# A change to a kernel

A Trainium2 kernel in raw Bass. Each change is traced through the code before it is run; then its result is given, and at the end why.

## The inputs

From the reference program:

~~~python
kernel_name = 'mk_dlrm_tower_d1_rec_r8_52bc2c'
~~~

The reference program's inputs, by name, type and shape:

~~~text
dense_ctx: float32 [2048, 16]
ids: int32 [2048, 32]
tbl_0: float32 [1250, 64]
tbl_1: float32 [1000, 64]
tbl_2: float32 [125000, 64]
tbl_3: float32 [1000, 64]
tbl_4: float32 [125000, 64]
tbl_5: float32 [1250, 64]
tbl_6: float32 [12500, 64]
tbl_7: float32 [125000, 64]
tbl_8: float32 [1000, 64]
tbl_9: float32 [1250, 64]
tbl_10: float32 [1250, 64]
tbl_11: float32 [12500, 64]
tbl_12: float32 [12500, 64]
tbl_13: float32 [1000, 64]
tbl_14: float32 [1250, 64]
tbl_15: float32 [12500, 64]
tbl_16: float32 [12500, 64]
tbl_17: float32 [1000, 64]
tbl_18: float32 [1000, 64]
tbl_19: float32 [12500, 64]
tbl_20: float32 [12500, 64]
tbl_21: float32 [1000, 64]
tbl_22: float32 [12500, 64]
tbl_23: float32 [1000, 64]
tbl_24: float32 [1250, 64]
tbl_25: float32 [1000, 64]
tbl_26: float32 [1250, 64]
tbl_27: float32 [1250, 64]
tbl_28: float32 [1000, 64]
tbl_29: float32 [1250, 64]
tbl_30: float32 [1000, 64]
tbl_31: float32 [1000, 64]
W_top1: float32 [544, 512]
b_top1: float32 [512]
W_top2: float32 [512, 256]
b_top2: float32 [256]
W_top3: float32 [256, 1]
L0_rec_kernels: float32 [496, 64, 64]
~~~

## The kernel

This version passes the check below.

~~~python
from contextlib import ExitStack
import concourse.bass as bass
from concourse import mybir
ALU = mybir.AluOpType
ACT = mybir.ActivationFunctionType
F32 = mybir.dt.float32
F32R = mybir.dt.float32r
I32 = mybir.dt.int32
P = 128
FEATURES = 32
D = 64
BATCH = 2048
DENSE = 16
H1 = 512
H2 = 256
CHUNK = 512
CHUNKS = BATCH // CHUNK
TILES = CHUNK // P
ROWS = FEATURES // 2
UNITS = [(m, a) for m in range(ROWS) for a in range(m + 1)]
NU = len(UNITS)
NB = NU // 2
LEFT = FEATURES - 1
KGROUPS = sum(2 * m + 1 for m in range(ROWS))
KBLOCK = 4
KBLOCKS = KGROUPS // KBLOCK
KCOLS = KBLOCK * P
KSLOTS = 4
GSLOTS = 4
XSLOTS = 4
TSLOTS = 3
PSLOTS = 4
ZGROUPS = 64
ZBANKS = -(-2 * NU // ZGROUPS)
Z_LAST_ROWS = 2 * (2 * NU % ZGROUPS) // 4
PAIR_PAD = 32
def unit_at(m, a):
    return m * (m + 1) // 2 + a
def k_groups(u):
    m, a = UNITS[u]
    return [m * m + 2 * a] if a == m else [m * m + 2 * a, m * m + 2 * a + 1]
K_LAST_UNIT = [next(u for u in range(NU) if KBLOCK * b + KBLOCK - 1 in k_groups(u)) for b in range(KBLOCKS)]
MLP_STEPS = ("h1 first", "h1 second", "h2", "y")
MLP_AT = {0: "h1 first", 2: "h1 second", 6: "h2", 9: "y"}
def chunk_order(first):
    order = [("turn", 0)] if first else [("turn", 0), ("turn", 1)]
    for u, (m, a) in enumerate(UNITS):
        if first:
            turn = m + 1 if a == max(0, m - 3) else ROWS
        else:
            turn = m + 2 if a == 0 else ROWS
            if u in MLP_AT:
                order.append(("mlp", MLP_AT[u]))
        if turn < ROWS:
            order.append(("turn", turn))
        order.append(("unit", u))
        if u % 2 == 1 and u >= 3:
            order.append(("sum", (u - 3) // 2))
    return order + [("sum", NB - 1), ("dense", 0)]
def psum_slots(first):
    users = [e for e in chunk_order(first) if e[0] in ("unit", "mlp")]
    return {e: (n % TSLOTS, users[n - TSLOTS] if n >= TSLOTS else None) for n, e in enumerate(users)}
K_SPLIT_AT = {}
for _b in range(KSLOTS, KBLOCKS):
    K_SPLIT_AT.setdefault(K_LAST_UNIT[_b - KSLOTS] + 1, []).append(_b)
def wait(eng, sem, c, per_chunk, n):
    if isinstance(c, int) and c * per_chunk + n <= 0:
        return
    eng.wait_ge(sem, c * per_chunk + n)
def program(nc, ids, dense, tables, kg, w1, w2, columns, y):
    ctx = ExitStack()
    with ctx:
        def sb(name, shape, dt=F32):
            return ctx.enter_context(nc.sbuf_tensor(name, shape, dt))
        def sem(name):
            return ctx.enter_context(nc.semaphore(name))
        x_hi = sb("x_hi", [P, LEFT, CHUNK], F32R)
        x_lo = sb("x_lo", [P, LEFT, CHUNK], F32R)
        x_pair = sb("x_pair", [P, XSLOTS, CHUNK])
        x_rows = sb("x_rows", [P, GSLOTS, TILES, 2 * D])
        k_ring = sb("k_ring", [P, KSLOTS, KCOLS], F32R)
        product = sb("product", [P, PSLOTS, 2, CHUNK])
        w1_sb = sb("w1_sb", [P, ZBANKS, H1])
        w2_sb = sb("w2_sb", [P, H1 // P, H2])
        columns_sb = sb("columns_sb", [P, H1 // P + 2 * (H2 // P)])
        b1_sb, b2_sb, w3_sb = columns_sb[:, 0:4], columns_sb[:, 4:6], columns_sb[:, 6:8]
        z_sb = sb("z_sb", [P, ZBANKS, CHUNK])
        h1_sb = sb("h1_sb", [P, H1 // P, CHUNK])
        h2_sb = sb("h2_sb", [P, H2 // P, CHUNK])
        ident = sb("ident", [P, P])
        selector = sb("selector", [P, 62])
        ids_sb = sb("ids_sb", [P, FEATURES * TILES], I32)
        dense_sb = sb("dense_sb", [P, TILES, PAIR_PAD])
        k_raw = h1_sb
        y_sb = h1_sb[0:1, 0, :]
        ps_t = ctx.enter_context(nc.psum_tensor("ps_t", [P, 2 * TSLOTS, CHUNK], F32))
        ps_z = ctx.enter_context(nc.psum_tensor("ps_z", [P, CHUNK], F32))
        ps_x = ctx.enter_context(nc.psum_tensor("ps_x", [P, CHUNK], F32))
        k_store = nc.dram_tensor("k_store", (P, KGROUPS * P), F32, kind="Internal").ap()
        weights_in = sem("weights_in")
        ones_set = sem("ones_set")
        consts_set = sem("consts_set")
        selector_set = sem("selector_set")
        ids_in = sem("ids_in")
        dense_in = sem("dense_in")
        gathered = [sem(f"gathered{s}") for s in range(GSLOTS)]
        may_gather = sem("may_gather")
        turned = sem("turned")
        hi_ready = sem("hi_ready")
        lo_ready = sem("lo_ready")
        x_ready = sem("x_ready")
        pair_ready = sem("pair_ready")
        k_raw_in = [sem(f"k_raw_in{s}") for s in range(KSLOTS)]
        k_hi_ready = sem("k_hi_ready")
        k_split = sem("k_split")
        k_stored = [sem(f"k_stored{s}") for s in range(KSLOTS)]
        k_loaded = [sem(f"k_loaded{s}") for s in range(KSLOTS)]
        t_ready = sem("t_ready")
        product_ready = sem("product_ready")
        sums_done = sem("sums_done")
        dense_free = sem("dense_free")
        z_copied = sem("z_copied")
        h1_summed = sem("h1_summed")
        h1_ready = sem("h1_ready")
        h2_summed = sem("h2_summed")
        h2_ready = sem("h2_ready")
        y_summed = sem("y_summed")
        y_ready = sem("y_ready")
        y_stored = sem("y_stored")
        WEIGHTS = 3 * 16
        block = ctx.enter_context(nc.Block())
        @block.sync
        def _(sp):
            for b in range(KBLOCKS + 2):
                if b < KBLOCKS:
                    if b >= KSLOTS:
                        sp.wait_ge(k_split, b - KSLOTS + 1)
                    for half in range(2):
                        sp.dma_start(k_raw[half * D:half * D + D, b % KSLOTS, :],
                                     kg[:, b * KCOLS:(b + 1) * KCOLS]).then_inc(k_raw_in[b % KSLOTS], 16)
                if b == 1:
                    sp.dma_start(w1_sb[:], w1.rearrange("(k p) n -> p k n", p=P)).then_inc(weights_in, 16)
                    sp.dma_start(w2_sb[:], w2.rearrange("(k p) n -> p k n", p=P)).then_inc(weights_in, 16)
                    sp.dma_start(columns_sb[:], columns).then_inc(weights_in, 16)
                if b >= 2:
                    o = b - 2
                    sp.wait_ge(k_split, o + 1)
                    sp.dma_start(k_store[:, o * KCOLS:(o + 1) * KCOLS],
                                 k_ring[:, o % KSLOTS, :].bitcast(F32)).then_inc(k_stored[o % KSLOTS], 16)
            for s in range(KSLOTS):
                sp.wait_ge(k_stored[s], 16 * (KBLOCKS // KSLOTS))
            with sp.Fori(1, CHUNKS) as c:
                for b in range(KBLOCKS):
                    if b < KSLOTS:
                        wait(sp, t_ready, c - 1, NU, K_LAST_UNIT[KBLOCKS + b - KSLOTS] + 1)
                    else:
                        wait(sp, t_ready, c, NU, K_LAST_UNIT[b - KSLOTS] + 1)
                    sp.dma_start(k_ring[:, b % KSLOTS, :].bitcast(F32),
                                 k_store[:, b * KCOLS:(b + 1) * KCOLS]).then_inc(k_loaded[b % KSLOTS], 16)
        @block.gpsimd
        def _(pool):
            nc.gpsimd.memset(ident[:], 1.0).then_inc(ones_set, 1)
            pool.wait_ge(ones_set, 1)
            nc.gpsimd.affine_select(out=ident[:], in_=ident[:], compare_op=ALU.is_equal, fill=0.0, base=0,
                                    pattern=[[-1, P]], channel_multiplier=1).then_inc(consts_set, 1)
            pool.wait_ge(consts_set, 1)
            with pool.Fori(0, CHUNKS) as c:
                pool.dma_start(ids_sb[:], ids[bass.ds(c * P, P), :]).then_inc(ids_in, 16)
                pool.wait_ge(ids_in, c * 16 + 16)
                pool.sem_inc(may_gather, 1)
                for m in range(ROWS):
                    if m >= GSLOTS:
                        pool.wait_ge(turned, c * ROWS + m - GSLOTS + 1)
                        pool.sem_inc(may_gather, 1)
                    for f in (2 * m, 2 * m + 1):
                        for t in range(TILES):
                            n = f * TILES + t
                            at = (f % 2) * D
                            nc.gpsimd.indirect_dma_start(
                                x_rows[:, m % GSLOTS, t, at:at + D], None, tables[f],
                                bass.IndirectOffsetOnAxis(ap=ids_sb[:, n:n + 1], axis=0),
                            ).then_inc(gathered[m % GSLOTS], 16)
                pool.wait_ge(dense_free, c + 1)
                pool.dma_start(dense_sb[:, :, Z_LAST_ROWS:Z_LAST_ROWS + DENSE],
                               dense[bass.ds(c * P, P), :].rearrange("p (t k) -> p t k", k=DENSE),
                               ).then_inc(dense_in, 16)
                pool.wait_ge(turned, c * ROWS + ROWS)
        def chunk_tensor(pe, c, first):
            slots = psum_slots(first)
            def turn(m):
                uses = ROWS // GSLOTS
                wait(pe, gathered[m % GSLOTS], c, 32 * TILES * uses, 32 * TILES * (m // GSLOTS + 1))
                wait(pe, pair_ready, c, ROWS, m)
                for t in range(TILES):
                    ins = pe.transpose(ps_x[:, t * P:(t + 1) * P], x_rows[:, m % GSLOTS, t, :], ident[:])
                ins.then_inc(turned, 1)
            def slot_free(user):
                slot, before = slots[user]
                if before is None:
                    wait(pe, product_ready, c, NU, 0)
                elif before[0] == "unit":
                    wait(pe, product_ready, c, NU, before[1] + 1)
                elif before[1] == "h1 first":
                    wait(pe, h1_ready, c, H1 // P, 2 - H1 // P)
                elif before[1] == "h1 second":
                    wait(pe, h1_ready, c, H1 // P, 0)
                elif before[1] == "h2":
                    wait(pe, h2_ready, c, H2 // P, 0)
                else:
                    wait(pe, y_ready, c, 1, 0)
                return slot
            def stage1(u):
                m, a = UNITS[u]
                slot = slot_free(("unit", u))
                if a == m:
                    wait(pe, x_ready, c, LEFT, 2 * m + 1)
                elif a == m - 1:
                    wait(pe, x_ready, c, LEFT, 2 * m)
                for g, k in enumerate(k_groups(u)):
                    b, at = divmod(k, KBLOCK)
                    if at == 0:
                        if first:
                            pe.wait_ge(k_split, b + 1)
                        else:
                            wait(pe, k_loaded[b % KSLOTS], c - 1, 16 * (KBLOCKS // KSLOTS),
                                 16 * (b // KSLOTS + 1))
                    weights = k_ring[:, b % KSLOTS, at * P:(at + 1) * P]
                    bank = ps_t[:, 2 * slot + g, :]
                    pe.matmul(bank, weights, x_hi[:, 2 * a + g, :], start=True, stop=False)
                    ins = pe.matmul(bank, weights, x_lo[:, 2 * a + g, :], start=False, stop=True)
                ins.then_inc(t_ready, 1)
            def stage2(n):
                wait(pe, product_ready, c, NU, 2 * n + 2)
                bank, at = divmod(4 * n, ZGROUPS)
                if at == 0:
                    wait(pe, z_copied, c, ZBANKS, bank)
                pair = at // 4
                for k in range(4):
                    u, g = 2 * n + k // 2, k % 2
                    m, a = UNITS[u]
                    moving = x_pair[:, m % XSLOTS, :] if a == m and g == 1 else product[:, u % PSLOTS, g, :]
                    ins = pe.matmul(ps_z[32 * k:32 * k + 32, :], selector[:, 30 - 2 * pair:62 - 2 * pair],
                                    moving, start=(pair == 0),
                                    stop=(pair == ZGROUPS // 4 - 1 or (n == NB - 1 and k > 0)))
                ins.then_inc(sums_done, 1)
            def add_dense():
                wait(pe, dense_in, c, 16, 16)
                for t in range(TILES):
                    ins = pe.matmul(ps_z[0:32, t * P:(t + 1) * P], dense_sb[:, t, :], ident[:],
                                    start=False, stop=(t == TILES - 1))
                ins.then_inc(dense_free, 1)
            for what, n in chunk_order(first):
                if what == "turn":
                    turn(n)
                elif what == "unit":
                    stage1(n)
                elif what == "sum":
                    stage2(n)
                elif what == "mlp":
                    mlp_tensor(pe, c - 1, n, slot_free((what, n)))
                else:
                    add_dense()
        def mlp_tensor(pe, c, step, slot):
            if step in ("h1 first", "h1 second"):
                for bank in range(2):
                    n = bank + 2 * (step == "h1 second")
                    for k in range(ZBANKS):
                        if n == 0:
                            wait(pe, z_copied, c, ZBANKS, k + 1)
                        ins = pe.matmul(ps_t[:, 2 * slot + bank, :], w1_sb[:, k, n * P:(n + 1) * P],
                                        z_sb[:, k, :], start=(k == 0), stop=(k == ZBANKS - 1))
                    ins.then_inc(h1_summed, 1)
            elif step == "h2":
                for n in range(H2 // P):
                    for k in range(H1 // P):
                        if n == 0:
                            wait(pe, h1_ready, c, H1 // P, k + 1)
                        ins = pe.matmul(ps_t[:, 2 * slot + n, :], w2_sb[:, k, n * P:(n + 1) * P],
                                        h1_sb[:, k, :], start=(k == 0), stop=(k == H1 // P - 1))
                    ins.then_inc(h2_summed, 1)
            else:
                for k in range(H2 // P):
                    wait(pe, h2_ready, c, H2 // P, k + 1)
                    ins = pe.matmul(ps_t[0:1, 2 * slot, :], w3_sb[:, k:k + 1], h2_sb[:, k, :],
                                    start=(k == 0), stop=(k == H2 // P - 1))
                ins.then_inc(y_summed, 1)
        @block.tensor
        def _(pe):
            pe.wait_ge(consts_set, 1)
            pe.wait_ge(selector_set, 3)
            chunk_tensor(pe, 0, True)
            pe.wait_ge(weights_in, WEIGHTS)
            with pe.Fori(1, CHUNKS) as c:
                chunk_tensor(pe, c, False)
            pe.wait_ge(product_ready, CHUNKS * NU)
            for slot, step in enumerate(MLP_STEPS):
                if slot >= TSLOTS:
                    pe.wait_ge(h1_ready, CHUNKS * (H1 // P))
                mlp_tensor(pe, CHUNKS - 1, step, slot % TSLOTS)
        def chunk_vector(dve, c, first):
            slots = psum_slots(first)
            def split_x(m):
                for f in range(2 * m, min(2 * m + 2, LEFT)):
                    lanes = slice((f % 2) * D, (f % 2) * D + D)
                    wait(dve, hi_ready, c, LEFT, f + 1)
                    dve.tensor_tensor(x_lo[lanes, f, :], x_pair[lanes, m % XSLOTS, :], x_hi[lanes, f, :],
                                      ALU.subtract).then_inc(lo_ready, 1)
            def split_k(b):
                dve.wait_ge(k_hi_ready, b + 1)
                dve.tensor_tensor(k_ring[D:P, b % KSLOTS, :], k_raw[D:P, b % KSLOTS, :],
                                  k_ring[D:P, b % KSLOTS, :], ALU.subtract).then_inc(k_split, 1)
            def multiply(u):
                m, a = UNITS[u]
                wait(dve, t_ready, c, NU, u + 1)
                if a == 0:
                    wait(dve, pair_ready, c, ROWS, m + 1)
                if u >= PSLOTS:
                    wait(dve, sums_done, c, NB, (u - PSLOTS) // 2 + 1)
                elif u == 0 and not first:
                    wait(dve, sums_done, c, NB, 0)
                slot = 2 * slots[("unit", u)][0]
                right = x_pair[:, m % XSLOTS, :]
                if a == m:
                    ins = dve.tensor_tensor(product[:, u % PSLOTS, 0, :], ps_t[:, slot, :], right, ALU.mult)
                else:
                    ins = dve.tensor_tensor(product[:, u % PSLOTS, :, :], ps_t[:, slot:slot + 2, :],
                                            x_pair[:, m % XSLOTS:m % XSLOTS + 1, :].to_broadcast([P, 2, CHUNK]),
                                            ALU.mult)
                ins.then_inc(product_ready, 1)
            if first:
                for b in range(KSLOTS):
                    split_k(b)
            turned_pairs = []
            for what, n in chunk_order(first):
                if what == "unit":
                    while turned_pairs and turned_pairs[0] <= UNITS[n][0]:
                        split_x(turned_pairs.pop(0))
                    multiply(n)
                if what in ("unit", "mlp"):
                    while turned_pairs:
                        split_x(turned_pairs.pop(0))
                if what == "turn":
                    turned_pairs.append(n)
                elif what == "unit" and first:
                    for b in K_SPLIT_AT.get(n, []):
                        split_k(b)
        @block.vector
        def _(dve):
            dve.memset(selector[:], 0.0).then_inc(selector_set, 1)
            dve.memset(dense_sb[:], 0.0).then_inc(dense_free, 1)
            dve.wait_ge(selector_set, 1)
            dve.memset(selector[0:D, 30:31], 1.0).then_inc(selector_set, 1)
            dve.memset(selector[D:P, 31:32], 1.0).then_inc(selector_set, 1)
            chunk_vector(dve, 0, True)
            with dve.Fori(1, CHUNKS) as c:
                chunk_vector(dve, c, False)
        def chunk_scalar(act, c, first):
            slots = psum_slots(first)
            def copy_x(m):
                wait(act, turned, c, ROWS, m + 1)
                if m >= XSLOTS:
                    last = unit_at(m - XSLOTS, m - XSLOTS)
                    wait(act, product_ready, c, NU, last + 1)
                    wait(act, sums_done, c, NB, last // 2 + 1)
                elif m == 0 and not first:
                    wait(act, product_ready, c, NU, 0)
                    wait(act, sums_done, c, NB, 0)
                pair = x_pair[:, m % XSLOTS, :]
                act.copy(pair, ps_x[:]).then_inc(pair_ready, 1)
                wait(act, pair_ready, c, ROWS, m + 1)
                features = range(2 * m, min(2 * m + 2, LEFT))
                own = [slice((f % 2) * D, (f % 2) * D + D) for f in features]
                other = [slice((1 - f % 2) * D, (1 - f % 2) * D + D) for f in features]
                for f, lanes in zip(features, own):
                    act.copy(x_hi[lanes, f, :], pair[lanes, :]).then_inc(hi_ready, 1)
                for f, lanes, far in zip(features, own, other):
                    act.copy(x_hi[far, f, :], pair[lanes, :])
                for f, lanes, far in zip(features, own, other):
                    wait(act, lo_ready, c, LEFT, f + 1)
                    act.copy(x_lo[far, f, :], x_lo[lanes, f, :]).then_inc(x_ready, 1)
            def round_k(b):
                wait(act, k_raw_in[b % KSLOTS], 0, 0, 32 * (b // KSLOTS + 1))
                if b >= KSLOTS:
                    act.wait_ge(t_ready, K_LAST_UNIT[b - KSLOTS] + 1)
                    act.wait_ge(k_stored[b % KSLOTS], 16 * (b // KSLOTS))
                act.copy(k_ring[:, b % KSLOTS, :], k_raw[:, b % KSLOTS, :]).then_inc(k_hi_ready, 1)
            def copy_z(k):
                if k < ZBANKS - 1:
                    wait(act, sums_done, c, NB, (k + 1) * ZGROUPS // 4)
                else:
                    wait(act, dense_free, c, 1, 2)
                act.copy(z_sb[:, k, :], ps_z[:]).then_inc(z_copied, 1)
            if first:
                for b in range(KSLOTS):
                    round_k(b)
            for what, n in chunk_order(first):
                if what == "turn":
                    copy_x(n)
                elif what == "unit" and first:
                    for b in K_SPLIT_AT.get(n, []):
                        round_k(b)
                elif what == "sum" and (n + 1) % (ZGROUPS // 4) == 0:
                    copy_z((n + 1) // (ZGROUPS // 4) - 1)
                elif what == "mlp":
                    mlp_scalar(act, c - 1, n, slots[(what, n)][0])
                elif what == "dense":
                    copy_z(ZBANKS - 1)
                    if not first:
                        wait(act, y_stored, c, 16, 0)
        def mlp_scalar(act, c, step, slot):
            if step in ("h1 first", "h1 second"):
                for bank in range(2):
                    n = bank + 2 * (step == "h1 second")
                    wait(act, h1_summed, c, H1 // P, n + 1)
                    act.activation(h1_sb[:, n, :], ps_t[:, 2 * slot + bank, :], ACT.Relu,
                                   bias=b1_sb[:, n:n + 1]).then_inc(h1_ready, 1)
            elif step == "h2":
                for n in range(H2 // P):
                    wait(act, h2_summed, c, H2 // P, n + 1)
                    act.activation(h2_sb[:, n, :], ps_t[:, 2 * slot + n, :], ACT.Relu,
                                   bias=b2_sb[:, n:n + 1]).then_inc(h2_ready, 1)
            else:
                wait(act, y_summed, c, 1, 1)
                act.copy(y_sb, ps_t[0:1, 2 * slot, :]).then_inc(y_ready, 1)
                wait(act, y_ready, c, 1, 1)
                act.dma_start(y[:, bass.ds(c * CHUNK, CHUNK)], y_sb).then_inc(y_stored, 16)
        @block.scalar
        def _(act):
            chunk_scalar(act, 0, True)
            act.wait_ge(weights_in, WEIGHTS)
            with act.Fori(1, CHUNKS) as c:
                chunk_scalar(act, c, False)
            for slot, step in enumerate(MLP_STEPS):
                mlp_scalar(act, CHUNKS - 1, step, slot % TSLOTS)
            act.wait_ge(y_stored, 16 * CHUNKS)
def pair_index(i, j):
    return i * (FEATURES - 1) - i * (i - 1) // 2 + j - i - 1
def kernel(**inputs):
    import numpy as np
    import concourse.bacc as bacc
    from concourse.bass_utils import run_bass_kernel_spmd
    k = np.asarray(inputs["L0_rec_kernels"])
    kg = np.zeros((D, KGROUPS, 2, D), k.dtype)
    w1 = np.asarray(inputs["W_top1"])
    w1_rows = np.zeros((ZBANKS * P, H1), w1.dtype)
    for u, (m, a) in enumerate(UNITS):
        for g in range(2):
            n = 2 * u + g
            row = (n // ZGROUPS) * P + (n % 4) * 32 + 2 * ((n % ZGROUPS) // 4)
            for half in range(2):
                i, j = 2 * a + g, 2 * m + half
                if a == m and g == 1:
                    w1_rows[row + half] = w1[j]
                elif i < j:
                    kg[:, k_groups(u)[g], half] = k[pair_index(i, j)]
                    w1_rows[row + half] = w1[FEATURES + pair_index(i, j)]
    dense_row = (ZBANKS - 1) * P + Z_LAST_ROWS
    w1_rows[dense_row:dense_row + DENSE] = w1[-DENSE:]
    ids = np.asarray(inputs["ids"]).reshape(CHUNKS, TILES, P, FEATURES).transpose(0, 2, 3, 1)
    dense = np.asarray(inputs["dense_ctx"]).reshape(CHUNKS, TILES, P, DENSE).transpose(0, 2, 1, 3)
    columns = np.concatenate([np.asarray(inputs[n]).reshape(-1, P) for n in ("b_top1", "b_top2", "W_top3")]).T
    arrays = {
        "ids": np.ascontiguousarray(ids).reshape(CHUNKS * P, FEATURES * TILES),
        "dense": np.ascontiguousarray(dense).reshape(CHUNKS * P, TILES * DENSE),
        "kg": kg.reshape(D, KGROUPS * P),
        "w1": w1_rows,
        "w2": np.asarray(inputs["W_top2"]),
        "columns": np.ascontiguousarray(columns),
    }
    for f in range(FEATURES):
        arrays[f"tbl_{f}"] = np.asarray(inputs[f"tbl_{f}"])
    nc = bacc.Bacc("TRN2", target_bir_lowering=False, num_devices=1)
    ap = {n: nc.dram_tensor(n, v.shape, mybir.dt.from_np(v.dtype), kind="ExternalInput").ap()
          for n, v in arrays.items()}
    y = nc.dram_tensor("y", (1, BATCH), F32, kind="ExternalOutput").ap()
    program(nc, ap["ids"], ap["dense"], [ap[f"tbl_{f}"] for f in range(FEATURES)], ap["kg"],
            ap["w1"], ap["w2"], ap["columns"], y)
    result = run_bass_kernel_spmd(nc, [arrays], core_ids=[0])
    return result.results[0]["y"].reshape(BATCH, 1)
~~~

## The check

Each version is built for the chip and then run in the instruction-level simulator with its race detector on. The run must end, and the outputs must be finite and agree with the reference within bounds. A version can fail by a data race, a semaphore race, a deadlock, NaN or inf, wrong values, a read of memory that it has not written, or a refusal by the build. The simulator fills memory that was never written with NaN and refuses most reads of bytes that still belong to an earlier tile.

## Change 1, to the kernel above

~~~diff
--- before.py
+++ after.py
@@ -63,6 +63,13 @@
 K_SPLIT_AT = {}
 for _b in range(KSLOTS, KBLOCKS):
     K_SPLIT_AT.setdefault(K_LAST_UNIT[_b - KSLOTS] + 1, []).append(_b)
+K_BY_POOL = tuple(b for b in range(24, 60) if b % 2)
+def wait_k_split(eng, k_split, k_split_by_pool, b):
+    by_pool = sum(other <= b for other in K_BY_POOL)
+    if b in K_BY_POOL:
+        eng.wait_ge(k_split_by_pool, by_pool)
+    else:
+        eng.wait_ge(k_split, b + 1 - by_pool)
 def wait(eng, sem, c, per_chunk, n):
     if isinstance(c, int) and c * per_chunk + n <= 0:
         return
@@ -113,6 +120,7 @@
         k_raw_in = [sem(f"k_raw_in{s}") for s in range(KSLOTS)]
         k_hi_ready = sem("k_hi_ready")
         k_split = sem("k_split")
+        k_split_by_pool = sem("k_split_by_pool")
         k_stored = [sem(f"k_stored{s}") for s in range(KSLOTS)]
         k_loaded = [sem(f"k_loaded{s}") for s in range(KSLOTS)]
         t_ready = sem("t_ready")
@@ -134,7 +142,7 @@
             for b in range(KBLOCKS + 2):
                 if b < KBLOCKS:
                     if b >= KSLOTS:
-                        sp.wait_ge(k_split, b - KSLOTS + 1)
+                        wait_k_split(sp, k_split, k_split_by_pool, b - KSLOTS)
                     for half in range(2):
                         sp.dma_start(k_raw[half * D:half * D + D, b % KSLOTS, :],
                                      kg[:, b * KCOLS:(b + 1) * KCOLS]).then_inc(k_raw_in[b % KSLOTS], 16)
@@ -144,7 +152,7 @@
                     sp.dma_start(columns_sb[:], columns).then_inc(weights_in, 16)
                 if b >= 2:
                     o = b - 2
-                    sp.wait_ge(k_split, o + 1)
+                    wait_k_split(sp, k_split, k_split_by_pool, o)
                     sp.dma_start(k_store[:, o * KCOLS:(o + 1) * KCOLS],
                                  k_ring[:, o % KSLOTS, :].bitcast(F32)).then_inc(k_stored[o % KSLOTS], 16)
             for s in range(KSLOTS):
@@ -157,6 +165,38 @@
                         wait(sp, t_ready, c, NU, K_LAST_UNIT[b - KSLOTS] + 1)
                     sp.dma_start(k_ring[:, b % KSLOTS, :].bitcast(F32),
                                  k_store[:, b * KCOLS:(b + 1) * KCOLS]).then_inc(k_loaded[b % KSLOTS], 16)
+        def chunk_pool(pool, c, first):
+            def gather(m):
+                if m >= GSLOTS:
+                    wait(pool, turned, c, ROWS, m - GSLOTS + 1)
+                pool.sem_inc(may_gather, 1)
+                for f in (2 * m, 2 * m + 1):
+                    for t in range(TILES):
+                        n = f * TILES + t
+                        at = (f % 2) * D
+                        nc.gpsimd.indirect_dma_start(
+                            x_rows[:, m % GSLOTS, t, at:at + D], None, tables[f],
+                            bass.IndirectOffsetOnAxis(ap=ids_sb[:, n:n + 1], axis=0),
+                        ).then_inc(gathered[m % GSLOTS], 16)
+            pool.dma_start(ids_sb[:], ids[bass.ds(c * P, P), :]).then_inc(ids_in, 16)
+            wait(pool, ids_in, c, 16, 16)
+            for m in range(GSLOTS):
+                gather(m)
+            for what, n in chunk_order(first):
+                if what == "turn" and n + GSLOTS < ROWS:
+                    gather(n + GSLOTS)
+                elif what == "unit" and first:
+                    for b in K_SPLIT_AT.get(n, []):
+                        if b in K_BY_POOL:
+                            pool.wait_ge(k_hi_ready, b + 1)
+                            nc.gpsimd.tensor_tensor(k_ring[D:P, b % KSLOTS, :], k_raw[D:P, b % KSLOTS, :],
+                                                    k_ring[D:P, b % KSLOTS, :], ALU.subtract,
+                                                    ).then_inc(k_split_by_pool, 1)
+            wait(pool, dense_free, c, 1, 1)
+            pool.dma_start(dense_sb[:, :, Z_LAST_ROWS:Z_LAST_ROWS + DENSE],
+                           dense[bass.ds(c * P, P), :].rearrange("p (t k) -> p t k", k=DENSE),
+                           ).then_inc(dense_in, 16)
+            wait(pool, turned, c, ROWS, ROWS)
         @block.gpsimd
         def _(pool):
             nc.gpsimd.memset(ident[:], 1.0).then_inc(ones_set, 1)
@@ -164,27 +204,9 @@
             nc.gpsimd.affine_select(out=ident[:], in_=ident[:], compare_op=ALU.is_equal, fill=0.0, base=0,
                                     pattern=[[-1, P]], channel_multiplier=1).then_inc(consts_set, 1)
             pool.wait_ge(consts_set, 1)
-            with pool.Fori(0, CHUNKS) as c:
-                pool.dma_start(ids_sb[:], ids[bass.ds(c * P, P), :]).then_inc(ids_in, 16)
-                pool.wait_ge(ids_in, c * 16 + 16)
-                pool.sem_inc(may_gather, 1)
-                for m in range(ROWS):
-                    if m >= GSLOTS:
-                        pool.wait_ge(turned, c * ROWS + m - GSLOTS + 1)
-                        pool.sem_inc(may_gather, 1)
-                    for f in (2 * m, 2 * m + 1):
-                        for t in range(TILES):
-                            n = f * TILES + t
-                            at = (f % 2) * D
-                            nc.gpsimd.indirect_dma_start(
-                                x_rows[:, m % GSLOTS, t, at:at + D], None, tables[f],
-                                bass.IndirectOffsetOnAxis(ap=ids_sb[:, n:n + 1], axis=0),
-                            ).then_inc(gathered[m % GSLOTS], 16)
-                pool.wait_ge(dense_free, c + 1)
-                pool.dma_start(dense_sb[:, :, Z_LAST_ROWS:Z_LAST_ROWS + DENSE],
-                               dense[bass.ds(c * P, P), :].rearrange("p (t k) -> p t k", k=DENSE),
-                               ).then_inc(dense_in, 16)
-                pool.wait_ge(turned, c * ROWS + ROWS)
+            chunk_pool(pool, 0, True)
+            with pool.Fori(1, CHUNKS) as c:
+                chunk_pool(pool, c, False)
         def chunk_tensor(pe, c, first):
             slots = psum_slots(first)
             def turn(m):
@@ -220,7 +242,7 @@
                     b, at = divmod(k, KBLOCK)
                     if at == 0:
                         if first:
-                            pe.wait_ge(k_split, b + 1)
+                            wait_k_split(pe, k_split, k_split_by_pool, b)
                         else:
                             wait(pe, k_loaded[b % KSLOTS], c - 1, 16 * (KBLOCKS // KSLOTS),
                                  16 * (b // KSLOTS + 1))
@@ -343,7 +365,8 @@
                     turned_pairs.append(n)
                 elif what == "unit" and first:
                     for b in K_SPLIT_AT.get(n, []):
-                        split_k(b)
+                        if b not in K_BY_POOL:
+                            split_k(b)
         @block.vector
         def _(dve):
             dve.memset(selector[:], 0.0).then_inc(selector_set, 1)
~~~

### Trace

1. Hunks in order.
 - New `K_BY_POOL` (odd blocks 25..59) and helper `wait_k_split`.
 - New semaphore `k_split_by_pool`.
 - SP: both `k_split` waits (the `k_raw` refill and the `k_store` store) become the helper.
 - New `chunk_pool(pool, c, first)`: ids load, gathers into `x_rows`, subtractions on `k_ring[D:P]`, dense load.
 - GpSimd body: `Fori(0, CHUNKS)` becomes one unrolled chunk plus `Fori(1, CHUNKS)`.
 - PE `stage1` uses the helper when `first`.
 - DVE skips `split_k(b)` for b in `K_BY_POOL`.

2. Counts. KGROUPS = 1+3+...+31 = 256, so KBLOCKS = 64. `range(24, 60)` with odd b gives 25, 27, ..., 59, which is 18 blocks, leaving 46 on DVE.
 - b=3: by_pool 0, `k_split >= 4`, as before.
 - b=24: by_pool 0, `k_split >= 25`; DVE has done 0..24, 25 blocks.
 - b=25: `k_split_by_pool >= 1`.
 - b=26: `k_split >= 27-1 = 26`; DVE's 26th increment is block 26.
 - b=59: pool >= 18. b=60: `k_split >= 61-18 = 43`; DVE has done 25 (0..24), then 26, 28, ..., 58 (17), then 60, so 43.
 - b=63: 46.
 Each value names exactly the block wanted. Only DVE increments one semaphore and only GpSimd the other, each in block order, so no wait can be met by the wrong increment.

3. Is every pool block reached by the new loop? The smallest is 25 >= KSLOTS, so all of them are in `K_SPLIT_AT`, under the key `K_LAST_UNIT[b-4]+1`. Block 59 uses block 55: groups 220..223, row 14 (196..224), offset 27, unit (14,13), u=105+13=118, key 119. That unit exists (NU=136), and the loop tests `what == "unit" and first`. ACT rounds the same b under the same key. Covered.

4. A `k_split` wait used to imply every earlier block too. Does some reader depend on that? PE takes the helper at each block's `at == 0` group, and all 256 groups are visited, so PE waits for every block itself. SP takes it for b-4 and o=b-2 at every b, again for each block. No reader skips a block.

5. `k_ring` slot reuse, block 29 over block 25 (slot 1). ACT `round_k(29)` waits `t_ready >= K_LAST_UNIT[25]+1`; PE raised that after waiting `k_split_by_pool >= 1`. It also waits `k_stored[1] >= 16*7`; the stores of 1, 5, ..., 25 are exactly 7, and store 25 was issued after the helper with 25. The GpSimd write, the PE read and the SP read all precede ACT's write.

6. `k_raw` slot reuse: the load of 29 waits for the helper with 25, the pool's completion increment, which follows its read of `k_raw[D:P,1]`. ACT's own read of `k_raw` precedes it through `pool.wait_ge(k_hi_ready, b + 1)`. The raw DMAs had landed before that ACT copy (`k_raw_in` at 32*(b//4+1)), and two loads in one slot never overlap in flight. The race on the refill does not exist.

7. `k_raw` is `h1_sb`. May chunk 1's ReLU write overtake the pool's read for block 59? ACT waits `h1_summed`, which PE raises in chunk 1 after `wait_k_split(..., 59)` in chunk 0. Ordered. SP's reload of `k_ring` in chunk 1 waits `t_ready` of the last units and all of `k_stored`, so it too follows.

8. Operand legality. `nc.gpsimd.tensor_tensor` reads and writes SBUF only; no PSUM operand. The inputs and output all start at partition 64. Output equals in1 exactly, element by element, so each Q7 core touches only its own partitions. The Trainium skill (GPSIMD Engine Reference) warns that consecutive Pool instructions do not order different cores; here consecutive subtractions use different slots, and none reads another's output. The types are fp32 minus float32r into float32r, the same triple DVE uses. The skill does not say whether GpSimd takes or rounds float32r; the low part is small, so a rounding difference there would hardly move the result. This is the residual risk of a refusal. The shared DVE/GpSimd port only blocks one side for an instruction's duration.

9. Gathers. First chunk: gather(0..3), then "turn n" brings gather(n+4), n=0..11, giving 4..15. Turns in the first order: 0, then m+1 for m=0..14, so all. Later order: 0, 1, then m+2. Each m issues 8 DMAs of 16, 128 = 32*TILES; PE expects 128*(m//4+1) plus 512 per chunk. gather(4) waits `turned >= c*16+1`, gather(15) `>= c*16+12`, as removed lines did. `sem_inc(may_gather, 1)` now fires 16 times instead of 13, and no wait names it.

10. Removed waits: ids_in c*16+16, turned per m, dense_free c+1, turned c*16+16. All four reappear through `wait`; with c=0 the values are 16, 1.., 1 and 16, none skipped. The next chunk's ids load still follows all gathers. `bass.ds(0, P)` with an integer matches the existing use with `CHUNKS - 1`.

11. Can the pool's new interleaving form a cycle? Before splitting block b at unit s_b it must pass the gathers of earlier turns, each waiting for PE's turn. PE is held by block b only at its first unit u_b. For b=25: K_LAST_UNIT[21] has groups 84..87, row 9, offset 6 for group 87, so unit (9,3), u=48 and s=49. Block 25 starts at group 100, unit (10,0), u=55. The turns before unit 49 lie before 55 in PE's order, so PE does them without block 25. For b=59, s=119 and the first group is 236: row 15 offset 11, unit (15,5), u=125. Same shape.

12. ACT's part: at a turn it waits `lo_ready`, which DVE may give only after multiplying the unit just behind that turn. That unit needs only blocks rounded and split at earlier units, since s_b < u_b. ACT, DVE and GpSimd all follow `chunk_order`, so earlier entries come first on each.

13. SP's part: load b sits behind store b-3, which needs split b-3. For b=28 that is block 25, keyed at 49, while round 28 is keyed at K_LAST_UNIT[24]+1: group 99, row 9 offset 18, unit (9,9)=54, so 55. GpSimd gets to block 25 after gathers whose turns precede unit 49. Apart from ACT's wait on `lo_ready` of step 12, no wait of the first chunk, which holds all the splits, points forward, so no cycle.

14. Tail of the first chunk: the pool reaches `dense_free >= 1` after block 59; the dense load feeds `add_dense`, last in PE's order. Turn 15 comes at unit (14,11), u=116, earlier. It drains.

15. Weighing. No fault was found. The riskiest new access is GpSimd's in-place write of `k_ring[D:P]`, closed on entry by `pool.wait_ge(k_hi_ready, b + 1)` and on exit by `eng.wait_ge(k_split_by_pool, by_pool)` on both PE and SP. What remains is a possible refusal of float32r on GpSimd, unsupported by any line. The forecast is a pass.

Verdict before the run: it passes the check (chance of passing: 88 in 100).

### Result

The version failed with a data race.

~~~text
RaceCondition: Serialization hazard (Pool instruction with Q7 core 4 reading SBUF partitions 64-79 then Pool instruction with Q7 core 0 reading SBUF partitions 64-79): the earlier instruction completes at semaphore $109 >= 384 and engine Pool has only waited for $109 >= 256 when the current instruction issues; two Q7 cores both reading, or both writing, the same 16 SBUF partitions at the same time can corrupt data and hang the Pool engine (seen on trn2 hardware). Make the Pool engine wait for the earlier instruction's completion before it issues the current one.
Earlier instruction:
I-959 :  PL DMACopy out=[dt.float32@x_rows_set+1984:[[2048, 128], [1, 64]]] in=[dt.float32@tbl_23_set:[[64, 1000], [1, 64]], dt.int32@ids_sb_set+95:[[128, 128], [1, 1]], R[Pool_last_index_957]] queue=qPoolDynamic mode=Copy oob_is_err=True cce_op=AluOpType.bypass single_packet=False ant_dge_precooked=False  update:S[gathered3]+=16
Current instruction:
I-1013 :  PL TensorTensor wait:S[k_hi_ready]>=26 out=[dt.float32r@k_ring_set+131584:[[2048, 64], [1, 512]]] in=[dt.float32@h1_sb_set+131584:[[2048, 64], [1, 512]], dt.float32r@k_ring_set+131584:[[2048, 64], [1, 512]]] op=AluOpType.subtract  update:S[k_split_by_pool]++1
~~~

## Trying a fix

I-959 is the gather of table 23 (pair 11), which raises `gathered3` to 384. Its cores read the index column in `ids_sb` over partitions 0-127, so core 4 reads 64-79. I-1013 is `nc.gpsimd.tensor_tensor` for block 25. It starts at `D` = 64, so core 0 reads 64-79. At unit 49 Pool has waited only for turn 7, which proves 256 on slot 3, and `k_hi_ready` proves nothing of pair 11. The added subtraction on `D:P` set this off; the next gather behind it meets the same mismatch. A repair can keep each core on its own partitions or wait on both sides. Every feature stands in both halves of `x_hi` and `x_lo`, so the low part of `k_ring` may lie in `0:D` for Pool's blocks, which needs no wait.

~~~diff
--- before.py
+++ after.py
@@ -190,6 +190,6 @@
                         if b in K_BY_POOL:
                             pool.wait_ge(k_hi_ready, b + 1)
-                            nc.gpsimd.tensor_tensor(k_ring[D:P, b % KSLOTS, :], k_raw[D:P, b % KSLOTS, :],
-                                                    k_ring[D:P, b % KSLOTS, :], ALU.subtract,
+                            nc.gpsimd.tensor_tensor(k_ring[0:D, b % KSLOTS, :], k_raw[0:D, b % KSLOTS, :],
+                                                    k_ring[0:D, b % KSLOTS, :], ALU.subtract,
                                                     ).then_inc(k_split_by_pool, 1)
             wait(pool, dense_free, c, 1, 1)
~~~

Starting at partition 0, cores 0-3 touch 0-63, the same partitions they serve in every gather, before and behind the subtraction. Both raw halves hold the same block and ACT rounds both, so the matmul sums the same four partial products with the halves exchanged. Counts and waits stay as they were, and all readers and refills cover both halves. The remaining risk is a different summation order or a float32r subtraction on Pool that differs in value, or a hidden second race; all look small. Chance of passing: 91 in 100.

The patched version passed the check.

The run confirms the repair in the simulator, not on a chip. The patch cures the fault: each core serves the same partitions in both instructions, with no wait added and no overlap given up. Pool's blocks now hold the low part in `0:D`, DVE's in `D:P`. "Pool has waited only for turn 7" is false: `gather(13)` waited for `turned` >= 10, through turn 9. "Every feature" means the `LEFT` = 31 in `x_hi`.

## Why change 1 failed

In a Pool compute instruction the Q7 cores count from the operand's start partition. Two cores both reading, or both writing, the same 16 partitions need a completion wait between them; that rule is the message's. The Trainium skill (GPSIMD Engine Reference) supplies its basis: consecutive Pool instructions are no barrier between cores. Before the change the Pool loop held no compute instruction, and the two ahead of it were fenced by `ones_set` and `consts_set`. A chip would be exposed too: the hazard is real on trn2, though this pair was not run there.

The trace in hindsight. Step 8 went wrong: "each Q7 core touches only its own partitions". It checked cores within one subtraction and between subtractions, and never compared the subtraction, starting at `D`, with the gathers reading `ids_sb[:, n:n + 1]` from partition 0. Its test, that none reads another's output, was also too narrow, since two reads suffice.

Step 9 counted the gathers and step 10 the removed waits, but neither asked what Pool had waited for on `gathered`. The printed code waits there only on PE, so the gathers of up to GSLOTS feature pairs (m=10 to 13 for block 25) can be unfinished at a split. Step 15 repeated the miss: `pool.wait_ge(k_hi_ready, b + 1)` orders the subtraction behind ACT's copy, not, for block 25, behind Pool's own gathers of m=10 to 13.

A wait was not the only remedy. The matmul is indifferent to which half holds the low part, so the start partition could be chosen to suit the cores.

The float32r refusal feared in steps 8 and 15 did not occur: the failing run reached the instruction, and the patched version keeps its types and passes. The deciding arithmetic of steps 2, 5 and 11 holds.

To carry over. When a compute instruction is added beside other Pool instructions, gathers or compute, map its Q7 cores from its operands' start partition and compare them with the cores of its neighbours. The check applies both before and behind the new instruction.
